# A change to a kernel

A Trainium2 kernel in Tile for eight cores. Each change is traced through the code before it is run; then its result is given, and at the end why.

## The inputs

From the reference program:

~~~python
kernel_name = 'mk_vit_tower_d1_tok_img1024_r4_9b05f6'
~~~

The reference program's inputs, by name, type and shape, before any split over the cores:

~~~text
x: bfloat16 [32, 3, 96, 96]
L0_tok_W: bfloat16 [256, 768]
L0_tok_b: bfloat16 [256]
L0_tok_cls_token: bfloat16 [1, 1, 256]
L0_tok_pos_embedding: bfloat16 [1, 37, 256]
L0_attn_Wq: bfloat16 [256, 256]
L0_attn_bq: bfloat16 [256]
L0_attn_Wk: bfloat16 [256, 256]
L0_attn_bk: bfloat16 [256]
L0_attn_Wv: bfloat16 [256, 256]
L0_attn_bv: bfloat16 [256]
L0_attn_Wo: bfloat16 [256, 256]
L0_attn_bo: bfloat16 [256]
L0_attn_gamma: bfloat16 [256]
L0_attn_beta: bfloat16 [256]
L0_ffn_switch_w: bfloat16 [256, 8]
L0_ffn_switch_b: bfloat16 [8]
L0_ffn_w1: bfloat16 [8, 256, 1024]
L0_ffn_b1: bfloat16 [8, 1024]
L0_ffn_w2: bfloat16 [8, 1024, 256]
L0_ffn_b2: bfloat16 [8, 256]
~~~

## The kernel

This version passes the check below.

~~~python
import contextlib
import numpy as np
from concourse import mybir
import concourse.bass as bass
from concourse.libnrt import PhysicalAddress, get_dma_mask_from_physical, logical_to_physical_core_id
BF = mybir.dt.bfloat16
F16 = mybir.dt.float16
F32 = mybir.dt.float32
AL = mybir.AluOpType
AF = mybir.ActivationFunctionType
AX = mybir.AxisListType
NEG = -1e30
CAP = 64
LIM = 64
def input_shard_spec():
    return {"x": (("core_a", "core_b", "hbm"), None, None, None)}
def _consts():
    import ml_dtypes
    cols = {}
    parts = []
    off = 0
    def add(name, a):
        nonlocal off
        full = np.zeros((128, a.shape[1]), np.float32)
        full[: a.shape[0]] = a
        cols[name] = (off, 128, a.shape[1])
        parts.append(full)
        off += a.shape[1]
    p = np.arange(128)
    sel = np.zeros((128, 128))
    for c in range(128):
        t = c % 64
        if t < 37:
            sel[t, c] = 1
            sel[37, c] = 1 if t > 0 else 0
            sel[38, c] = 1 if t == 0 else 0
    add("sel", sel)
    t = np.arange(37)
    add("mask", np.where(t[None, :] > t[:, None], NEG, 0.0))
    add("maskT", np.where(t[:, None] > t[None, :], NEG, 0.0))
    add("negI", np.where((p[:, None] % 64) == t[None, :], -1.0, 0.0))
    add("blk", ((p[:, None] // 64) == (p[None, :] // 64)) * ((p[:, None] % 64) < 37) * 1.0)
    add("hmask", ((p[:, None] // 16) == np.arange(8)[None, :]) * 1.0)
    add("iota8", np.where((p[:, None] % 64) < 37, np.arange(8)[None, :], -1.0))
    add("tri", (p[:, None] < p[None, :]) * 1.0)
    add("off8", np.tile(np.arange(8)[None, :] * float(CAP), (128, 1)))
    return np.concatenate(parts, 1).astype(ml_dtypes.bfloat16), cols
def kernel(tc, ins, outs):
    nc = tc.nc
    out = outs[0]
    x = ins["x"]
    carr, cidx = _consts()
    cdram = nc.inline_tensor(carr, name="kconsts")
    NS = 8 * CAP
    with contextlib.ExitStack() as st:
        sb = st.enter_context(tc.sbuf_pool(name="sb", bufs=1))
        ps = st.enter_context(tc.psum_pool(name="ps", bufs=7))
        fps = st.enter_context(tc.psum_pool(name="fps", bufs=1))
        def pst(shape, dt=F32):
            n = int(np.prod(shape[1:]))
            t = ps.tile([128, 2048 // (4 if dt == F32 else 2)], dt, name="bank", tag="bank")
            v = t[:, 0:n]
            if len(shape) == 3:
                v = v.rearrange("p (a b) -> p a b", b=shape[2])
            elif len(shape) == 4:
                v = v.rearrange("p (a b c) -> p a b c", b=shape[2], c=shape[3])
            return v
        xa = sb.tile([72, 1536], BF, name="xa")
        nc.sync.dma_start(out=xa[:], in_=x.rearrange("b c (hp ph) w -> (b c hp) (ph w)", ph=16))
        wsb = sb.tile([128, 2, 768], BF, name="wsb")
        nc.scalar.dma_start(out=wsb[:], in_=ins["L0_tok_W"].rearrange("(a p) k -> p a k", p=128))
        nc.scalar.preload_act_table_set("natural_log_exp_and_others")
        cst = sb.tile([128, carr.shape[1]], BF, name="cst")
        nc.sync.dma_start(out=cst[:], in_=cdram[:, :])
        def C(name):
            o, r, w = cidx[name]
            return cst[0:r, o: o + w]
        identt = sb.tile([128, 128], BF, name="identt")
        nc.gpsimd.memset(identt[:], 1.0)
        nc.gpsimd.affine_select(out=identt[:], in_=identt[:], compare_op=AL.is_equal, fill=0.0,
                                base=0, pattern=[[-1, 128]], channel_multiplier=1)
        ident = identt[:]
        zt = sb.tile([128, 512], BF, name="zt")
        nc.vector.memset(zt[:].bitcast(mybir.dt.uint32), 0)
        pos = sb.tile([128, 256], BF, name="pos")
        nc.vector.memset(pos[:].bitcast(mybir.dt.uint32), 0)
        rows = sb.tile([128, 5, 256], BF, name="rows")
        nc.vector.memset(rows[:].rearrange("p a b -> p (a b)").bitcast(mybir.dt.uint32), 0)
        swb = sb.tile([128, 8], BF, name="swb")
        nc.vector.memset(swb[:], 0.0)
        nc.gpsimd.dma_start(out=pos[0:37, :], in_=ins["L0_tok_pos_embedding"][0])
        nc.gpsimd.dma_start(out=pos[37:38, :], in_=ins["L0_tok_b"][:].unsqueeze(0))
        nc.gpsimd.dma_start(out=pos[38:39, :], in_=ins["L0_tok_cls_token"][0])
        wk = sb.tile([128, 2, 256], BF, name="wk")
        wq = sb.tile([128, 2, 256], BF, name="wq")
        wv = sb.tile([128, 2, 256], BF, name="wv")
        wo = sb.tile([128, 2, 256], BF, name="wo")
        for t, n in ((wk, "Wk"), (wq, "Wq"), (wv, "Wv"), (wo, "Wo")):
            nc.sync.dma_start(out=t[:], in_=ins["L0_attn_" + n].rearrange("(a p) k -> p a k", p=128))
        bnat = sb.tile([68, 128], BF, name="bnat")
        nc.gpsimd.dma_start(out=bnat[0:2, :], in_=ins["L0_attn_bq"].rearrange("(a p) -> a p", p=128))
        nc.gpsimd.dma_start(out=bnat[2:4, :], in_=ins["L0_attn_bk"].rearrange("(a p) -> a p", p=128))
        swt = sb.tile([128, 2, 8], BF, name="swt")
        nc.scalar.dma_start(out=swt[:], in_=ins["L0_ffn_switch_w"].rearrange("(a p) k -> p a k", p=128))
        for i, (n, eng) in enumerate((("bv", nc.gpsimd), ("gamma", nc.sync), ("beta", nc.sync), ("bo", nc.sync))):
            eng.dma_start(out=rows[0:1, i, :], in_=ins["L0_attn_" + n][:].unsqueeze(0))
        nc.sync.dma_start(out=bnat[4:68, :], in_=ins["L0_ffn_b1"].rearrange("e (a p) -> (e a) p", p=128))
        b2 = sb.tile([8, 256], BF, name="b2")
        nc.sync.dma_start(out=b2[:], in_=ins["L0_ffn_b2"][:, :])
        last_small = nc.gpsimd.dma_start(out=swb[0:1, :], in_=ins["L0_ffn_switch_b"][:].unsqueeze(0))
        w1a = sb.tile([128, 8, 2, 1024], BF, name="w1a")
        w2a = sb.tile([128, 8, 8, 256], BF, name="w2a")
        w1 = []
        w2 = []
        nw = 0
        for e in range(8):
            a = w1a[:, e]
            b = w2a[:, e]
            for t, s in ((a, ins["L0_ffn_w1"][e].rearrange("(a p) f -> p a f", p=128)),
                         (b, ins["L0_ffn_w2"][e].rearrange("(a p) d -> p a d", p=128))):
                d = nc.sync.dma_start(out=t, in_=s)
                nw += 1
                if nw == 1:
                    tc.add_manual_dep(d.ins, last_small.ins.name, mybir.DependencyInfo(
                        mybir.DependencyClass.Sync, mybir.DependencyReason.DATA), reason="bulk weights after the small loads")
            w1.append(a)
            w2.append(b)
        epst = sb.tile([128, 1], F32, name="epst")
        nc.vector.memset(epst[:], 1e-5)
        ones = sb.tile([128, 128], BF, name="ones")
        nc.vector.memset(ones[:], 1.0)
        xT = sb.tile([128, 6, 4, 64], BF, name="xT")
        nc.vector.memset(xT[:].rearrange("p a b c -> p (a b c)").bitcast(mybir.dt.uint32), 0)
        va = sb.tile([128, 2, 16, 17], BF, name="va")
        nc.gpsimd.memset(va[:], 1.0)
        pT = [[sb.tile([128, 296 + 32], BF, name=f"pT{g}{c}") for c in range(2)] for g in range(2)]
        for g in range(2):
            for c in range(2):
                nc.gpsimd.memset(pT[g][c][:, 296:], 1.0)
        qT = sb.tile([128, 2, 4, 64], BF, name="qT")
        nc.gpsimd.memset(qT[:], 0.0)
        iot = sb.tile([128, NS], F16, name="iot")
        ioti = sb.tile([128, NS], mybir.dt.int32, name="ioti")
        nc.gpsimd.iota(ioti[:], pattern=[[1, NS]], base=1, channel_multiplier=0)
        nc.gpsimd.tensor_copy(iot[:], ioti[:])
        every = sb.tile([128, 7, 512], BF, name="every")
        hmx = sb.tile([128, 8, 74], BF, name="hmx")
        nc.gpsimd.tensor_copy(hmx[:], C("hmask").unsqueeze(2).to_broadcast((128, 8, 74)))
        nIx = sb.tile([128, 37, 8], BF, name="nIx")
        nc.gpsimd.tensor_copy(nIx[:], C("negI").unsqueeze(2).to_broadcast((128, 37, 8)))
        fbank = fps.tile([128, 512], F32, name="fbank")
        def fill(n, w=512):
            for _ in range(n):
                nc.tensor.matmul(fbank[:, 0:w], zt[:, 0:128], zt[:, 0:w], start=True, stop=True)
        DVE = mybir.EngineType.DVE
        st.enter_context(tc.manual_schedule(engines={
            mybir.EngineType.PE, mybir.EngineType.DVE, mybir.EngineType.Activation}))
        fill(6)
        xav = xa[:].rearrange("p (h ph wp pw) -> p h ph wp pw", h=2, ph=8, wp=6)
        xap = sb.tile([72, 2, 6, 8, 16], BF, name="xap")
        for h in range(2):
            nc.vector.tensor_copy(xap[:, h], xav[:, h].rearrange("p ph wp pw -> p wp ph pw"))
        xps = []
        for h in range(2):
            p = pst([128, 3, 4, 36])
            pv = p.rearrange("p c b (hp wp) -> p b c hp wp", wp=6)
            for wp in range(6):
                nc.tensor.matmul(pv[:, :, :, :, wp], xap[:, h, wp].rearrange("p a b -> p (a b)"), ident[0:72, 0:72], start=True, stop=True)
            xps.append(p)
        xTv = xT[:].rearrange("p (c h) b t -> p h c b t", h=2)
        nc.scalar.copy(xTv[:, 0, :, :, 1:37], xps[0])
        nc.vector.tensor_copy(xTv[:, 1, :, :, 1:37], xps[1])
        wT = sb.tile([128, 2, 6, 128], BF, name="wT")
        wTv = wT[:].rearrange("p e k c -> p k e c")
        for kh in range(2):
            p = pst([128, 3, 2, 128], BF)
            for k in range(3):
                for ec in range(2):
                    nc.tensor.transpose(p[:, k, ec, :], wsb[:, ec, (3 * kh + k) * 128: (3 * kh + k) * 128 + 128], ident)
            if kh == 0:
                nc.scalar.copy(wTv[:, 0:3], p)
            else:
                nc.vector.tensor_copy(wTv[:, 3:6], p)
        def rstd(mv, name):
            ln = sb.tile([128, 1], F32, name=name + "ln")
            nc.scalar.activation(ln[:], mv[:, 1:2], AF.Ln, bias=epst[:, 0:1])
            rs = sb.tile([128, 1], F32, name=name + "rs")
            nc.scalar.activation(rs[:], ln[:], AF.Exp, scale=-0.5)
            return rs
        def stats(src, name):
            s6 = sb.tile([128, 6], F32, name=name + "s6")
            nc.vector.bn_stats(s6[:], src)
            mv = sb.tile([128, 2], F32, name=name + "mv")
            nc.vector.bn_aggr(mv[:], s6[:])
            return mv, rstd(mv, name)
        hb = sb.tile([128, 2, 256], F32, name="hb")
        hs = [sb.tile([128, 256], F32, name=f"hs{g}") for g in range(2)]
        xnT = sb.tile([128, 2, 256], BF, name="xnT")
        h2 = sb.tile([128, 2, 256], BF, name="h2")
        h2T = sb.tile([128, 2, 256], BF, name="h2T")
        xn2 = sb.tile([128, 2, 256], BF, name="xn2")
        onehot = sb.tile([128, 2, 8], BF, name="onehot")
        prob = sb.tile([128, 2], F32, name="prob")
        kb = sb.tile([128, 2, 8, 148], BF, name="kb")
        kT = sb.tile([128, 2, 148], BF, name="kT")
        gb = sb.tile([128, 512], F32, name="gb")
        swbb = sb.tile([128, 8], F32, name="swbb")
        bcol = sb.tile([128, 68], F32, name="bcol")
        bq4 = sb.tile([128, 2], F32, name="bq4")
        wo2 = sb.tile([128, 2, 2, 256], BF, name="wo2")
        swc = sb.tile([128, 2, 2, 8], BF, name="swc")
        G = [dict(), dict()]
        def embed(g):
            G[g]["h"] = pst([128, 256])
            for k in range(6):
                nc.tensor.matmul(G[g]["h"], xT[:, k, 2 * g: 2 * g + 2, :].rearrange("p a b -> p (a b)"),
                                 wT[:, :, k, :], start=(k == 0), stop=False)
            nc.tensor.matmul(G[g]["h"], C("sel"), pos[:], start=False, stop=True)
        def apply1(g):
            mv, rs = G[g]["st"]
            xn = sb.tile([128, 256], BF, name=f"xn{g}")
            nc.vector.tensor_scalar(xn[:], G[g]["h"], mv[:, 0:1], rs[:, 0:1], AL.subtract, AL.mult)
            G[g]["xn"] = xn
        def xt(src, dst):
            q = pst([128, 2, 128], BF)
            for c in range(2):
                nc.tensor.transpose(q[:, c, :], src[:, c * 128: c * 128 + 128], ident)
            nc.scalar.copy(dst, q)
        def cmp(k, g):
            return xnT[:, k, g * 128: g * 128 + 128].rearrange("p (i t) -> p i t", t=64)[:, :, 0:37]
        def proj(g):
            for n, w in (("K", wk), ("Q", wq)):
                p = pst([128, 2, 74])
                for c in range(2):
                    for k in range(2):
                        nc.tensor.matmul(p[:, c, :], w[:, k, c * 128: c * 128 + 128], cmp(k, g), start=(k == 0), stop=(k == 1))
                G[g][n] = p
        def kev(g):
            for c in range(2):
                nc.scalar.activation(kT[:, c, g * 74: g * 74 + 74], G[g]["K"][:, c, :], AF.Identity, bias=bcol[:, 2 + c: 3 + c])
        def qev(g, c):
            nc.vector.tensor_scalar(qT[:, c, 2 * g: 2 * g + 2, 0:37], G[g]["Q"][:, c, :].rearrange("p (i t) -> p i t", t=37),
                                    0.25, bq4[:, c: c + 1], AL.mult, AL.add)
        def kbld(g, c):
            kk = kT[:, c, g * 74: g * 74 + 74]
            nc.vector.tensor_tensor(kb[:, c, 0:6, g * 74: g * 74 + 74], kk.unsqueeze(1).to_broadcast((128, 6, 74)), hmx[:, 0:6], AL.mult)
            nc.gpsimd.tensor_tensor(kb[:, c, 6:8, g * 74: g * 74 + 74], kk.unsqueeze(1).to_broadcast((128, 2, 74)), hmx[:, 6:8], AL.mult)
        def vproj(g):
            p = pst([128, 256])
            for k in range(2):
                nc.tensor.matmul(p, xnT[:, k, g * 128: g * 128 + 128], wv[:, k, :], start=(k == 0), stop=False)
            nc.tensor.matmul(p, ones[:], rows[:, 0, :], start=False, stop=True)
            nc.scalar.copy(va[:, g, :, 0:16], p.rearrange("p (h d) -> p h d", d=16))
        def scores(g, c):
            S = pst([128, 8, 37])
            nc.tensor.matmul(S, C("sel"), C("mask").unsqueeze(1).to_broadcast((128, 8, 37)), start=True, stop=False)
            for j in range(2):
                i = (2 * g + j) * 37
                nc.tensor.matmul(S[64 * j: 64 * j + 64], qT[:, c, 2 * g + j, :], kb[:, c, :, i: i + 37], start=False, stop=True)
            G[g]["S", c] = S
        def scoresT(g, c):
            T = pst([128, 8, 37])
            nc.tensor.matmul(T, C("sel"), C("maskT").unsqueeze(1).to_broadcast((128, 8, 37)), start=True, stop=False)
            for h in range(8):
                for j in range(2):
                    i = (2 * g + j) * 37
                    nc.tensor.matmul(T[64 * j: 64 * j + 37, h, :], kb[:, c, h, i: i + 37], qT[:, c, 2 * g + j, 0:37], start=False, stop=False)
            G[g]["T", c] = T
        def smax(g, c):
            m = sb.tile([128, 8], BF, name=f"m{g}{c}")
            nc.vector.tensor_reduce(m[:], G[g]["S", c], AX.X, AL.max)
            D = sb.tile([128, 37, 8], BF, name=f"D{g}{c}")
            nc.vector.tensor_tensor(D[:], m[:].unsqueeze(1).to_broadcast((128, 37, 8)), nIx[:], AL.mult)
            G[g]["D", c] = D
        def sexp(g, c):
            T = G[g]["T", c]
            nc.tensor.matmul(T, C("blk"), G[g]["D", c][:].rearrange("p t h -> p h t"), start=False, stop=True)
            nc.scalar.activation(pT[g][c][:, 0:296], T.rearrange("p a b -> p (a b)"), AF.Exp)
        def pv(g, c):
            if c == 0:
                G[g]["O"] = pst([128, 16, 17])
            O = G[g]["O"]
            for h in range(8):
                hh = c * 8 + h
                for j in range(2):
                    nc.tensor.matmul(O[64 * j: 64 * j + 64, hh, :], pT[g][c][64 * j: 64 * j + 37, h * 37: h * 37 + 64],
                                     va[64 * j: 64 * j + 37, g, hh, :], start=True, stop=True)
        def onorm(g):
            O = G[g]["O"]
            ri = sb.tile([128, 16], F32, name=f"ri{g}")
            nc.vector.reciprocal(ri[:], O[:, :, 16])
            on = sb.tile([128, 16, 16], BF, name=f"on{g}")
            nc.vector.tensor_tensor(on[:], O[:, :, 0:16], ri[:].unsqueeze(2).to_broadcast((128, 16, 16)), AL.mult)
            G[g]["on"] = on
        def oproj(g):
            oT = sb.tile([128, 2, 128], BF, name=f"oT{g}")
            xt(G[g]["on"][:].rearrange("p a b -> p (a b)"), oT[:])
            G[g]["oT"] = oT
        def wproj(g, i):
            y = pst([128, 256])
            nc.tensor.matmul(y, ones[:], rows[:, 3 + i, :], start=True, stop=False)
            for c in range(2):
                nc.tensor.matmul(y, G[g]["oT"][:, c, :], wo2[:, c, i, :], start=False, stop=(c == 1))
            G[g]["y", i] = y
        def ystat(g):
            sq = sb.tile([128, 1], F32, name=f"sq{g}")
            yj = sb.tile([128, 256], F32, name=f"yj{g}")
            nc.scalar.activation(yj[:], G[g]["y", 0], AF.Square, accum_out=sq[:])
            ln = sb.tile([128, 1], F32, name=f"yln{g}")
            nc.scalar.activation(ln[:], sq[:], AF.Ln, bias=epst[:, 0:1], scale=1.0 / 256)
            rs = sb.tile([128, 1], F32, name=f"yrs{g}")
            nc.scalar.activation(rs[:], ln[:], AF.Exp, scale=-0.5)
            G[g]["st2"] = None, rs
        def resid(g):
            mv, rs = G[g]["st2"]
            nc.vector.scalar_tensor_tensor(h2[:, g, :], G[g]["y", 1], rs[:, 0:1], hb[:, g, :], AL.mult, AL.add)
        def apply3(g):
            mv, rs = G[g]["st3"]
            nc.vector.tensor_scalar(xn2[:, g, :], h2[:, g, :], mv[:, 0:1], rs[:, 0:1], AL.subtract, AL.mult)
        def logits(g):
            u = pst([128, 8])
            for c in range(2):
                for i in range(2):
                    nc.tensor.matmul(u, h2T[:, c, g * 128: g * 128 + 128], swc[:, c, i, :], start=(c + i == 0), stop=(c + i == 2))
            G[g]["u"] = u
        def routeL(g):
            L = sb.tile([128, 8], F32, name=f"L{g}")
            nc.vector.scalar_tensor_tensor(L[:], G[g]["u"], G[g]["st3"][1][:, 0:1], swbb[:], AL.mult, AL.add)
            G[g]["L"] = L
        def routeM(g):
            m8 = sb.tile([128, 8], F32, name=f"m8{g}")
            nc.vector.max(m8[:], G[g]["L"][:])
            G[g]["m8"] = m8
        def routeI(g):
            mi = sb.tile([128, 8], mybir.dt.uint32, name=f"mi{g}")
            nc.vector.max_index(mi[:], G[g]["m8"][:], G[g]["L"][:])
            G[g]["mi"] = mi
        def routeO(g):
            nc.vector.tensor_tensor(onehot[:, g, :], C("iota8"), G[g]["mi"][:, 0:1].to_broadcast((128, 8)), AL.is_equal)
        def route(g):
            routeL(g)
            routeM(g)
            routeI(g)
            routeO(g)
        def rprob(g):
            nm = sb.tile([128, 1], F32, name=f"nm{g}")
            nc.gpsimd.tensor_scalar(nm[:], G[g]["m8"][:, 0:1], -1.0, None, AL.mult)
            ex = sb.tile([128, 8], F32, name=f"ex{g}")
            se = sb.tile([128, 1], F32, name=f"se{g}")
            nc.scalar.activation(ex[:], G[g]["L"][:], AF.Exp, bias=nm[:, 0:1], accum_out=se[:, 0:1])
            nc.vector.reciprocal(prob[:, g: g + 1], se[:])
            nc.gpsimd.tensor_scalar(onehotp[:, g, :], onehot[:, g, :], prob[:, g: g + 1], None, AL.mult)
            for hf in range(2):
                nc.gpsimd.tensor_scalar(SelP[:, g, hf * H: hf * H + H], iot[:, hf * H: hf * H + H], slot[:, g: g + 1], prob[:, g: g + 1],
                                        AL.is_equal, AL.mult)
        uu = sb.tile([128, 2, 8], F32, name="uu")
        rr = sb.tile([128, 2, 8], F32, name="rr")
        slot = sb.tile([128, 2], F32, name="slot")
        tmp = sb.tile([128, 2, 8], F32, name="tmp")
        Sel = sb.tile([128, 2, NS], BF, name="Sel")
        xsT = sb.tile([128, 2, NS], BF, name="xsT")
        SelP = sb.tile([128, 2, NS], BF, name="SelP")
        onehotp = sb.tile([128, 2, 8], BF, name="onehotp")
        H = NS // 2
        def rankmm(g):
            R = pst([128, 8])
            G[g]["R"] = R
            nc.tensor.matmul(R, C("tri"), onehot[:, g, :], start=True, stop=(g == 0))
            if g:
                nc.tensor.matmul(R, ones[:], onehot[:, 0, :], start=False, stop=True)
        def rank1(g):
            R = G[g]["R"]
            nc.vector.scalar_tensor_tensor(uu[:, g, :], R, float(LIM), onehot[:, g, :], AL.is_lt, AL.mult)
            nc.vector.scalar_tensor_tensor(rr[:, g, :], R, 1.0, C("off8"), AL.add, AL.add)
        def rank2(g):
            nc.vector.scalar_tensor_tensor(tmp[:, g, :], rr[:, g, :], 1.0, uu[:, g, :], AL.mult, AL.mult, accum_out=slot[:, g: g + 1])
        CH = ((0, 128), (128, NS))
        def mksel(g, h):
            a, b = CH[h]
            nc.vector.tensor_scalar(Sel[:, g, a: b], iot[:, a: b], slot[:, g: g + 1], None, AL.is_equal)
        XS = {}
        def xsmm(g, h):
            a, b = CH[h]
            for k in range(2):
                if g == 0:
                    XS[h, k] = pst([128, b - a])
                nc.tensor.matmul(XS[h, k], xn2[:, g, k * 128: k * 128 + 128], Sel[:, g, a: b], start=(g == 0), stop=(g == 1))
        def xsev(h):
            a, b = CH[h]
            nc.scalar.copy(xsT[:, 0, a: b], XS[h, 0])
            nc.vector.tensor_copy(xsT[:, 1, a: b], XS[h, 1])
        wsum = sb.tile([128, 3], F32, name="wsum")
        wmean = sb.tile([128, 3], F32, name="wmean")
        swf = sb.tile([128, 2, 8], F32, name="swf")
        embed(0)
        embed(1)
        nc.vector.tensor_reduce(wsum[:, 0:2], wo[:], AX.X, AL.add)
        G[0]["st"] = stats(G[0]["h"], "l10")
        nc.vector.tensor_scalar(wmean[:, 0:2], wsum[:, 0:2], 1.0 / 256, None, AL.mult)
        G[1]["st"] = stats(G[1]["h"], "l11")
        p = pst([128, 68], BF)
        nc.tensor.transpose(p, bnat[:, :], ident[0:68, 0:68])
        pg = pst([128, 512])
        nc.tensor.matmul(pg, ones[:], rows[:, 1:3, :].rearrange("p a b -> p (a b)"), start=True, stop=True)
        p2 = pst([128, 2, 8])
        nc.tensor.matmul(p2[:, 0, :], ones[:], swb[:], start=True, stop=True)
        for c in range(2):
            nc.tensor.matmul(p2[:, 1, :], ones[:], swt[:, c, :], start=(c == 0), stop=(c == 1))
        fill(1)
        apply1(0)
        xt(G[0]["xn"], xnT[:, :, 0:128])
        nc.vector.tensor_copy(bcol[:], p)
        apply1(1)
        nc.vector.tensor_scalar(bq4[:], bcol[:, 0:2], 0.25, None, AL.mult)
        nc.vector.tensor_copy(swbb[:], p2[:, 0, :])
        nc.vector.scalar_tensor_tensor(swf[:], p2[:, 1:2, :].to_broadcast((128, 2, 8)), -1.0 / 256, swt[:], AL.mult, AL.add)
        nc.vector.tensor_reduce(wsum[0:1, 2:3], rows[0:1, 3, :], AX.X, AL.add)
        fill(1)
        proj(0)
        kev(0)
        xt(G[1]["xn"], xnT[:, :, 128:256])
        nc.scalar.copy(gb[:], pg)
        qev(0, 0)
        kbld(0, 0)
        qev(0, 1)
        kbld(0, 1)
        for c in range(2):
            nc.vector.tensor_scalar(wo2[:, c, 0, :], wo[:, c, :], wmean[:, c: c + 1], None, AL.subtract)
        fill(1)
        vproj(0)
        proj(1)
        kev(1)
        for g in range(2):
            nc.scalar.copy(hs[g][:], G[g]["h"])
        scores(0, 0)
        scoresT(0, 0)
        smax(0, 0)
        qev(1, 0)
        scores(0, 1)
        kbld(1, 0)
        scoresT(0, 1)
        smax(0, 1)
        qev(1, 1)
        kbld(1, 1)
        for c in range(2):
            nc.gpsimd.tensor_tensor(wo2[:, c, 1, :], wo2[:, c, 0, :], gb[:, 0:256], AL.mult)
        nc.vector.tensor_scalar(wmean[0:1, 2:3], wsum[0:1, 2:3], 1.0 / 256, None, AL.mult)
        nc.vector.tensor_scalar(rows[0:1, 3, :], rows[0:1, 3, :], wmean[0:1, 2:3], None, AL.subtract)
        nc.gpsimd.tensor_tensor(rows[0:1, 4, :], rows[0:1, 3, :], gb[0:1, 0:256], AL.mult)
        for g in range(2):
            last_hb = nc.gpsimd.tensor_tensor(hb[:, g, :], hs[g][:], gb[:, 256:512], AL.add)
        ms = nc.gpsimd.memset(every[:].rearrange("p a b -> p (a b)").bitcast(mybir.dt.uint32), 0)
        tc.add_manual_dep(ms.ins, last_hb.ins.name, mybir.DependencyInfo(
            mybir.DependencyClass.NoSync, mybir.DependencyReason.DATA), reason="clear the landing area when Pool is idle")
        sexp(0, 0)
        scores(1, 0)
        sexp(0, 1)
        smax(1, 0)
        vproj(1)
        scoresT(1, 0)
        pv(0, 0)
        fill(1)
        scores(1, 1)
        sexp(1, 0)
        pv(0, 1)
        smax(1, 1)
        scoresT(1, 1)
        onorm(0)
        sexp(1, 1)
        nc.vector.tensor_copy(swc[:, :, 0, :], swf[:])
        nc.vector.tensor_tensor(swc[:, :, 1, :], swf[:], swc[:, :, 0, :], AL.subtract)
        pv(1, 0)
        oproj(0)
        fill(2)
        pv(1, 1)
        wproj(0, 0)
        ystat(0)
        onorm(1)
        wproj(0, 1)
        oproj(1)
        fill(1)
        resid(0)
        wproj(1, 0)
        xt(h2[:, 0, :], h2T[:, :, 0:128])
        ystat(1)
        G[0]["st3"] = stats(h2[:, 0, :], "l30")
        wproj(1, 1)
        fill(1)
        logits(0)
        fill(2)
        resid(1)
        xt(h2[:, 1, :], h2T[:, :, 128:256])
        routeL(0)
        s6 = sb.tile([128, 6], F32, name="l31s6")
        nc.vector.bn_stats(s6[:], h2[:, 1, :])
        routeM(0)
        mv = sb.tile([128, 2], F32, name="l31mv")
        nc.vector.bn_aggr(mv[:], s6[:])
        G[1]["st3"] = mv, rstd(mv, "l31")
        routeI(0)
        fill(1)
        logits(1)
        apply3(0)
        routeO(0)
        rankmm(0)
        fill(3)
        routeL(1)
        rank1(0)
        routeM(1)
        rank2(0)
        routeI(1)
        mksel(0, 0)
        routeO(1)
        xsmm(0, 0)
        rankmm(1)
        mksel(0, 1)
        apply3(1)
        rank1(1)
        rank2(1)
        xsmm(0, 1)
        fill(2)
        mksel(1, 0)
        mksel(1, 1)
        xsmm(1, 0)
        xsmm(1, 1)
        rprob(0)
        rprob(1)
        nc.scalar.preload_act_table_set("gelu_apprx_tanh_and_others")
        xsev(0)
        xsev(1)
        cnt = pst([128, 8])
        for g in range(2):
            nc.tensor.matmul(cnt, ones[:], onehot[:, g, :], start=(g == 0), stop=(g == 1))
        over = sb.tile([128, 2, 8], F32, name="over")
        nc.vector.tensor_tensor(over[:], onehot[:], uu[:], AL.subtract)
        most = sb.tile([128, 1], mybir.dt.int32, name="most")
        nc.vector.tensor_reduce(most[:], cnt, AX.X, AL.max)
        SelT = sb.tile([128, 4, 2, 128], BF, name="SelT")
        def do_selT():
            p = pst([128, 4, 256], BF)
            for k in range(4):
                for g in range(2):
                    nc.tensor.transpose(p[:, k, g * 128: g * 128 + 128], SelP[:, g, k * 128: k * 128 + 128], ident)
            nc.vector.tensor_copy(SelT[:].rearrange("p a b c -> p a (b c)"), p)
        gp = st.enter_context(tc.sbuf_pool(name="gp", bufs=3))
        Y = [pst([128, 256]) for g in range(2)]
        ohT = sb.tile([8, 256], BF, name="ohT")
        def ystart():
            ohp = pst([8, 256], BF)
            for g in range(2):
                nc.tensor.transpose(ohp[0:8, g * 128: g * 128 + 128], onehotp[:, g, :], ident)
            nc.scalar.copy(ohT[:], ohp[0:8, :])
        def yb2():
            for g in range(2):
                nc.tensor.matmul(Y[g], ohT[:, g * 128: g * 128 + 128], b2[:], start=True, stop=False)
        def yh2():
            for g in range(2):
                nc.tensor.matmul(Y[g], ident, h2[:, g, :], start=False, stop=False)
        A = {}
        def layer1(e):
            p = pst([128, 8, CAP])
            for f in range(8):
                for k in range(2):
                    nc.tensor.matmul(p[:, f, :], w1[e][:, k, f * 128: f * 128 + 128], xsT[:, k, e * CAP: e * CAP + CAP],
                                     start=(k == 0), stop=(k == 1))
            z = gp.tile([128, 8, CAP], F32, name="z", tag="z")
            nc.vector.tensor_tensor(z[:], p, bcol[:, 4 + 8 * e: 12 + 8 * e].unsqueeze(2).to_broadcast((128, 8, CAP)), AL.add)
            a = gp.tile([128, 8, CAP], BF, name="a", tag="a", bufs=5)
            nc.scalar.activation(a[:], z[:], AF.Gelu_apprx_tanh)
            A[e] = a
        def layer2(k):
            p = pst([128, 256])
            for f in range(8):
                for j in range(2):
                    nc.tensor.matmul(p[64 * j: 64 * j + 64], A[2 * k + j][:, f, :], w2[2 * k + j][:, f, :], start=(f == 0), stop=(f == 7))
            yk = gp.tile([128, 256], BF, name="yk", tag="yk")
            nc.vector.tensor_copy(yk[:], p)
            return yk
        def combine(k, yk):
            for g in range(2):
                nc.tensor.matmul(Y[g], SelT[:, k, g, :], yk[:], start=False, stop=(k == 3))
        def overflow():
            n_most = nc.values_load(most[0:1, 0:1], min_val=0, max_val=148)
            with tc.If(n_most > LIM):
                fz = sb.tile([128, 2, 256], F32, name="fz")
                nc.vector.memset(fz[:], 0.0)
                fa = sb.tile([128, 8, 256], BF, name="fa")
                fx = sb.tile([128, 2, 256], BF, name="fx")
                fp = [pst([128, 256]) for _ in range(3)]
                for g in range(2):
                    for k in range(2):
                        nc.tensor.matmul(fp[k][:, 0:128], xn2[:, g, k * 128: k * 128 + 128], ident, start=True, stop=True)
                        nc.vector.tensor_copy(fx[:, k, g * 128: g * 128 + 128], fp[k][:, 0:128])
                with tc.For_i(0, 8, 1) as e:
                    for f in range(8):
                        p = fp[f % 2]
                        for k in range(2):
                            nc.tensor.matmul(p, w1a[:, bass.ds(e, 1), k, f * 128: f * 128 + 128].rearrange("p o f -> p (o f)"),
                                             fx[:, k, :], start=(k == 0), stop=(k == 1))
                        nc.scalar.activation(fa[:, f, :], p, AF.Gelu_apprx_tanh, bias=bcol[:, bass.ds(4 + 8 * e + f, 1)])
                    for g in range(2):
                        q = fp[2]
                        for f in range(8):
                            nc.tensor.matmul(q, fa[:, f, g * 128: g * 128 + 128],
                                             w2a[:, bass.ds(e, 1), f, :].rearrange("p o d -> p (o d)"), start=(f == 0), stop=(f == 7))
                        nc.vector.scalar_tensor_tensor(fz[:, g, :], q, over[:, g, bass.ds(e, 1)], fz[:, g, :], AL.mult, AL.add)
                fo = sb.tile([128, 2, 256], BF, name="fo")
                for g in range(2):
                    nc.vector.tensor_scalar(fo[:, g, :], fz[:, g, :], prob[:, g: g + 1], None, AL.mult)
                    nc.tensor.matmul(Y[g], ident, fo[:, g, :], start=False, stop=False)
        layer1(0)
        layer1(1)
        layer1(2)
        layer1(3)
        layer1(4)
        y0 = layer2(0)
        layer1(5)
        y1 = layer2(1)
        ystart()
        do_selT()
        layer1(6)
        layer1(7)
        yb2()
        yh2()
        combine(0, y0)
        combine(1, y1)
        y2 = layer2(2)
        y3 = layer2(3)
        combine(2, y2)
        overflow()
        combine(3, y3)
        ob = sb.tile([128, 2, 256], BF, name="ob")
        nc.scalar.copy(ob[:, 0, :], Y[0])
        nc.vector.tensor_copy(ob[:, 1, :], Y[1])
        ov = out.rearrange("(r g j) t d -> t j (r g) d", g=2, j=2)
        obf = ob[:].rearrange("p g d -> p (g d)")
        for j in range(2):
            (nc.sync if j == 0 else nc.scalar).dma_start(out=ov[:, j, 0:2], in_=ob[64 * j: 64 * j + 37])
        with tc.collective(replica_groups=[list(range(8))], shared_outs=[every[:]], sems=2) as cc:
            near, far = cc.sems
            for arm in tc.SwitchCoreId([mybir.EngineType.Pool]):
                node = arm.node_id_4
                rank = arm.logical % 8
                root = arm.logical - rank
                phys = [logical_to_physical_core_id(root + r, node, trn_type="TRN2") for r in range(8)]
                masks = [get_dma_mask_from_physical(phys[r], phys[0]) for r in range(8)]
                if rank == 0:
                    cc.wait_entry_barrier(synchronizes=[every[:]])
                    cc.wait_inc(near, 2 * sum(bin(m).count("1") for m in masks[1:4]), acquire=[every[:, 0:3]])
                    cc.wait_inc(far, 2 * sum(bin(m).count("1") for m in masks[4:8]), acquire=[every[:, 3:7]])
                else:
                    to = PhysicalAddress.from_phys(phys[0], node_id=node)
                    for j in range(2):
                        cc.remote_dma(every[64 * j: 64 * j + 37, rank - 1, :], obf[64 * j: 64 * j + 37], remote_sem=near if rank < 4 else far,
                                      pid=to.pnc, routing_id=to.rid, dma_engine_mask=masks[rank])
        for a, b in ((0, 3), (3, 7)):
            for j in range(2):
                (nc.sync if j == 0 else nc.scalar).dma_start(out=ov[:, j, 2 + 2 * a: 2 + 2 * b],
                                                             in_=every[64 * j: 64 * j + 37, a: b].rearrange("p r (g d) -> p (r g) d", g=2))
~~~

## The check

Each version is built for the chip and then run in the instruction-level simulator with its race detector on. The run must end, and the outputs must be finite and agree with the reference within bounds. A version can fail by a data race, a semaphore race, a deadlock, NaN or inf, wrong values, a read of memory that it has not written, or a refusal by the build. The simulator fills memory that was never written with NaN and refuses most reads of bytes that still belong to an earlier tile. Tile gives a tile its slot at its first write; tiles of one tag take their slots in the order in which the code first writes them, while other ready work may be reordered; a deadlock over slots is found when the kernel is built. The race detector takes semaphore waits and drains, with what follows from them, as order. Queue order serves between TensorE's matmuls and transposes, except in the row-tile case below; on another engine it does not order a compute instruction's write after an earlier compute instruction's read, whatever the distance. It also counts as data races, when nothing orders them, two engines on one PSUM bank and 32-partition quadrant, reads included; two matmuls from different row tiles of one tiling mode into one bank and quadrant; and two Pool instructions in which different Q7 cores both read or both write the same 16 partitions, the cores being counted from each operand's start partition. A wait on an engine's compute instruction covers its earlier compute instructions. Most reads of SBUF or PSUM bytes last written under another tensor's name are refused, padding included.

## Change 1, to the kernel above

~~~diff
--- before.py
+++ after.py
@@ -561,7 +561,7 @@
             p = pst([128, 8, CAP])
             for f in range(8):
                 for k in range(2):
-                    nc.tensor.matmul(p[:, f, :], w1[e][:, k, f * 128: f * 128 + 128], xsT[:, k, e * CAP: e * CAP + CAP],
+                    nc.tensor.matmul(p[:, f, 0:32], w1[e][:, k, f * 128: f * 128 + 128], xsT[:, k, e * CAP: e * CAP + 32],
                                      start=(k == 0), stop=(k == 1))
             z = gp.tile([128, 8, CAP], F32, name="z", tag="z")
             nc.vector.tensor_tensor(z[:], p, bcol[:, 4 + 8 * e: 12 + 8 * e].unsqueeze(2).to_broadcast((128, 8, CAP)), AL.add)
~~~

### Trace

1. The diff has one hunk, in `layer1(e)`. The matmul output changes from `p[:, f, :]` to `p[:, f, 0:32]`, and the moving operand from `xsT[:, k, e * CAP: e * CAP + CAP]` to `xsT[:, k, e * CAP: e * CAP + 32]`. It touches one PSUM bank of tag `bank`, and `xsT`. No semaphore, tag or declared shape changes: `p = pst([128, 8, CAP])` and `z` keep 8 x 64 columns.

2. Legality of the new operands. The output is [128, 32] fp32 with unit step, starting at column 64f, so byte 256f of the bank. For f=0 it covers bytes 0 to 127, for f=3 bytes 768 to 895, for f=7 bytes 1792 to 1919. All of it lies within one 2048-byte bank, and is 4-byte aligned. The moving operand is [128, 32] bf16 and the stationary one is `w1[e][:, k, f * 128: f * 128 + 128]`, 128 x 128. The sizes match (K=128, N=32), so this operand form gives no reason for a refusal.

3. Reads of `xsT`. For e=0 the columns are 0 to 31, for e=4 they are 256 to 287, for e=7 they are 448 to 479. `xsev(0)` writes columns 0 to 127 and `xsev(1)` columns 128 to 511, for both k. Every read is a subset of what the passing kernel read, written under the same name. That place closes on `nc.scalar.copy(xsT[:, 0, a: b], XS[h, 0])` and its VectorE partner.

4. Accumulation bits. For each f, k=0 has `start=True` and k=1 `start=False`. The Trainium skill's PSUM page says that a first matmul clears the bits over the whole 2 KiB bank on the quadrants written, without touching the data, and that a later one adds where the bit is set. At f=1 the bits of f=0 are cleared, but the f=0 sum is already complete after its two matmuls, and no later matmul returns to it. The 32 columns of each f therefore hold correct sums.

5. The consumer. Does anything read the other 32 columns? The next line is `nc.vector.tensor_tensor(z[:], p, bcol[...].unsqueeze(2).to_broadcast((128, 8, CAP)), AL.add)`. Operand `p` is the whole [128, 8, 64] view, 2048 bytes per partition. The matmuls of this tile write 8 x 32 x 4 = 1024 of those bytes. Unwritten under this tile are bytes 128 to 255 at f=0, 896 to 1023 at f=3 and 1920 to 2047 at f=7.

6. Could those bytes have been supplied some other way? `pst` only takes `ps.tile([128, 512], ...)` with tag `bank` and slices it; there is no memset. No other instruction in `layer1` writes `p`. Clearing the bits does not write data either, by the same PSUM page. So the upper halves hold whatever was in that slot before.

7. What was there? Tag `bank` has seven slots and by `layer1(0)` far more than seven tiles have been written: `xps`, `wT` transposes, `G[g]["h"]`, scores, `XS`, `cnt` and so on. The slot given to `layer1(0)` at its first matmul is a reused one, previously owned by an earlier tile. For example, an `XS[1, k]` tile writes 384 columns, bytes 0 to 1535, which covers byte 128; `cnt` writes only bytes 0 to 31 and leaves an older tile's data beyond. Whichever slot is given, bytes 128 to 255 were either written by an earlier tile or never written. The check refuses the first kind of read, and the second would fail too, as a read of memory that it has not written. This is the failure, and it occurs at e=0 on any schedule.

8. Downstream, briefly. `z`, then `a`, cover all 64 columns, and `layer2` uses `A[2 * k + j][:, f, :]` at full width, so slots 32 to 63 of every expert would carry that leftover data into `yk`. `SelT` still selects them for tokens of rank 32 to 63, because `LIM` is 64 and `over` only catches ranks of 64 or more. An expert with more than 32 of the 148 tokens would then give wrong values; whether the routing reaches that count is not shown. This lies after step 7.

9. Order and space. The VectorE add still follows the matmuls on the same tile, and slot lifetimes are as before. No new conflict or cycle over slots appears.

10. Weighing: the read in `layer1(0)` of half a bank that its own tile never wrote is certain on every schedule and precedes any possible value error from dropped slots. The forecast is a refused read of another tile's bytes.

Verdict before the run: it reads memory that it has not written, or goes out of bounds (chance of passing: 3 in 100).

### Result

The version read memory that it had not written, or went out of bounds.

~~~text
concourse.bass_interp.WorkerFailure: Worker process crashed during simulation: 1 (exit code 1), 2 (exit code 1), 3 (exit code 1), 4 (exit code 1), 5 (exit code 1), 6 (exit code 1), 7 (exit code 1), 8 (exit code 1)
Worker 1 raised RuntimeError: Attempt to read data for psum tensor bank_741 (id: 48) accessed memory that's potentially conflicting with
- bank_448 (line 61, id: 24)
- bank_591 (line 61, id: 31)
~~~

## Trying a fix

Steps 5 to 7 found it: `bank_741` is likely the tile `p` of a `layer1` call, and `bank_448` and `bank_591` earlier owners of its bytes. The add and Gelu must stop at column 32, `a` needs zeros beyond, and `LIM` must be 32 for step 8's dropped ranks.

~~~diff
--- before.py
+++ after.py
@@ -12,5 +12,5 @@
 NEG = -1e30
 CAP = 64
-LIM = 64
+LIM = 32
 def input_shard_spec():
     return {"x": (("core_a", "core_b", "hbm"), None, None, None)}
@@ -565,7 +565,8 @@
                                      start=(k == 0), stop=(k == 1))
             z = gp.tile([128, 8, CAP], F32, name="z", tag="z")
-            nc.vector.tensor_tensor(z[:], p, bcol[:, 4 + 8 * e: 12 + 8 * e].unsqueeze(2).to_broadcast((128, 8, CAP)), AL.add)
+            nc.vector.tensor_tensor(z[:, :, 0:32], p[:, :, 0:32], bcol[:, 4 + 8 * e: 12 + 8 * e].unsqueeze(2).to_broadcast((128, 8, 32)), AL.add)
             a = gp.tile([128, 8, CAP], BF, name="a", tag="a", bufs=5)
-            nc.scalar.activation(a[:], z[:], AF.Gelu_apprx_tanh)
+            nc.vector.memset(a[:, :, 32:], 0.0)
+            nc.scalar.activation(a[:, :, 0:32], z[:, :, 0:32], AF.Gelu_apprx_tanh)
             A[e] = a
         def layer2(k):
~~~

Every column read from `p` and `z` is now written, and the zeros in `a` keep `layer2` and `combine` finite at full width. Ranks of 32 and more get slot 0 and go through `over` to `overflow()`. The new risk is that this branch may now execute where it did not before, with a fault of its own. The memset adds one first write per `a` tile, whose slot is freed by an earlier `layer2`, so no cycle over slots arises. Chance of passing: 85 in 100.

The patched version passed the check.

The pass confirms that the patched reads and writes agree, and the fault is cured; the patched version was not run on a chip. No run tested `LIM = 32` alone, and whether the `tc.If` body executed is not shown. "whose slot is freed by an earlier `layer2`" holds for the last three `a` tiles only: five slots serve the first five. The patch gives up slots 32 to 63, which `layer2` still multiplies as zeros.

## Why change 1 failed

The rule is the check's: most reads of bytes last written under another tensor's name are refused, and this VectorE add's read is one of them. Before the change the sixteen matmuls of `layer1` wrote all 512 fp32 columns of `p`, so the full-width add met only its own tile's data.

A chip would not object to the read: by the PSUM page `first_mm` clears bits, not data, so old values pass through Gelu into slots 32 to 63 of each expert.

The trace in hindsight. The forecast was right, and steps 5 to 7 decided it. The example tiles in step 7, `XS[1, k]` and `cnt`, were guesses at the owner; the result names two earlier bank tiles without saying which instructions wrote them. Step 8's possible wrong values, 32 computed slots against a `LIM` of 64, were not reached in the failing version; the patched version sends those ranks to `overflow()`.

To carry over. When a change narrows the columns that matmuls write into a PSUM tile, check that every reader of that tile narrows with them, or that another instruction writes the remaining columns of the tile before they are read, since `first_mm` clears bits and leaves the unwritten bytes as the slot's earlier owner left them.
